# A change to a kernel

A Trainium2 kernel in raw Bass. Each change is traced through the code before it is run; then its result is given, and at the end why.

## The inputs

From the reference program:

~~~python
kernel_name = 'mk_conv_seq_d1_conv_nhwc96_fe286c'
_drawn_inputs = setup_inputs
def setup_inputs(seed: int = 0):
    np.random.seed(seed)
    _w = jnp.asarray
    def _rec_inputs():
        import jax
        import jax.numpy as jnp
        _gk = jax.random.key(seed)
        x = -9.26e-05 + 0.9999 * jax.random.normal(jax.random.fold_in(_gk, 1), (8, 512, 96, 96), jnp.float32)
        return x
    x = _rec_inputs()
    def _L0_conv_setup():
        import jax, jax.numpy as jnp
        import numpy as np
        B, C, H, W = (8, 512, 96, 96)
        CQ = C // 8
        NEG = jnp.float32(1e+30)
        ks = jax.random.split(jax.random.key(seed), 8)
        s = 0.05
        return {'x': jax.random.normal(ks[0], (B, C, H, W), jnp.float32), 'Wq': jax.random.normal(ks[1], (CQ, C), jnp.float32) * s, 'bq': jnp.zeros((CQ,), jnp.float32), 'Wk': jax.random.normal(ks[2], (CQ, C), jnp.float32) * s, 'bk': jnp.zeros((CQ,), jnp.float32), 'Wv': jax.random.normal(ks[3], (C, C), jnp.float32) * s, 'bv': jnp.zeros((C,), jnp.float32), 'gamma': jnp.full((1,), 0.1, jnp.float32)}
    _L0_conv_all = _L0_conv_setup()
    _L0_conv_in = {k: v for k, v in _L0_conv_all.items() if k in ('Wq', 'bq', 'Wk', 'bk', 'Wv', 'bv', 'gamma', )}
    del _L0_conv_all
    return {
        "x": x,
        "L0_conv_Wq": _L0_conv_in["Wq"],
        "L0_conv_bq": _L0_conv_in["bq"],
        "L0_conv_Wk": _L0_conv_in["Wk"],
        "L0_conv_bk": _L0_conv_in["bk"],
        "L0_conv_Wv": _L0_conv_in["Wv"],
        "L0_conv_bv": _L0_conv_in["bv"],
        "L0_conv_gamma": _L0_conv_in["gamma"],
    }
def setup_inputs(seed=0):
    import zlib
    import numpy as np
    out = dict(_drawn_inputs(seed))
    spreads = {'L0_conv_bq': (0.0, 0.321), 'L0_conv_bk': (0.0, 0.8), 'L0_conv_bv': (0.0, 0.8)}
    factors = {}
    for name, (base, spread) in spreads.items():
        noise = np.random.default_rng([zlib.crc32(name.encode()), seed]).standard_normal(out[name].shape)
        drawn = base * np.exp(spread * noise) if base else spread * noise
        out[name] = jnp.asarray(drawn.astype(out[name].dtype))
    for name, factor in factors.items():
        out[name] = (out[name] * factor).astype(out[name].dtype)
    return out
~~~

## The kernel

This version passes the check below. Parts that the changes do not touch are left out, as marked.

~~~python
from contextlib import ExitStack
import concourse.bass as bass
from concourse import mybir
ALU = mybir.AluOpType
ACT = mybir.ActivationFunctionType
AX_X = mybir.AxisListType.X
AX_XY = mybir.AxisListType.XY
F32 = mybir.dt.float32
F32R = mybir.dt.float32r
P = 128
N = 96
POS = N * N
ROWS = 4
CP = ROWS * N
CHUNKS = N // ROWS
ERING = 4
PRING = 3
PRING_C = 4
PIECE = 2
PIECES = N // PIECE
CRING = 6
RRING = 3
CBANKS = 4
RBANKS = 4
BLOCK = 32
BLOCKS = N // BLOCK
A_FIRST, A_LAST = 6, 17
B_FIRST, B_LAST = 18, 22
B_EACH = 5
def a_chunks(n):
    return [2 * (n - A_FIRST), 2 * (n - A_FIRST) + 1] if A_FIRST <= n <= A_LAST else []
def b_groups(n):
    first = (n - B_FIRST) * B_EACH
    return list(range(first, min(first + B_EACH, CHUNKS))) if B_FIRST <= n <= B_LAST else []
def out_slot(n):
    return n % (CHUNKS - 1)
def criss_cross_attention(nc, x, x_col, x_row, wqk_t, wv_t, bqk, bv, gamma, out):
    B = x.shape[0]
    C = wv_t.shape[0]
    CT = C // P
    CQ = wqk_t.shape[1] // 2
    assert x.shape[1] == CHUNKS and x.shape[2] == P and x.shape[3] == CT * CP and 2 * CQ == P
    HALVES = 2
    halves = [slice(h * CT // HALVES, (h + 1) * CT // HALVES) for h in range(HALVES)]
    SLOT = CT * CP
    e_dram = nc.dram_tensor("e_scratch", (2, B, CHUNKS, BLOCKS, N, ROWS * BLOCK), F32, kind="Internal").ap()
    ctx = ExitStack()
    with ctx:
        def sb(name, shape, dt=F32, at=None):
            return (at or ctx).enter_context(nc.sbuf_tensor(name, shape, dt))
        def sem(name):
            return ctx.enter_context(nc.semaphore(name))
        with ExitStack() as s1:
            XA = sb("XA", [P, 2, CT, CP], F32, s1)
            Sx = sb("Sx", [P, 2, CT, CP], F32R, s1)
            E = sb("E", [P, ERING, CP], F32, s1)
            KQ = sb("KQ", [P, POS], F32, s1)
            Kg = sb("Kg", [P, 2, CP], F32, s1)
            st = sb("st", [P, 4, N], F32, s1)
            mx_c = sb("mx_c", [P, N], F32, s1)
            zs_c = sb("zs_c", [P, N], F32, s1)
        with ExitStack() as s2:
            sb("below_first", [P, 12, CT, CP], F32, s2)
            XA_first = sb("XA_first", [P, 2, CT, CP], F32, s2)
            Sx_first = sb("Sx_first", [P, 2, CT, CP], F32R, s2)
            raw_v = sb("raw_v", [P, CT, C], F32, s2)
            raw_qk = sb("raw_qk", [P, CT, P], F32, s2)
        Y = sb("Y", [P, CHUNKS + 1, CT, CP])
        SX_SLOTS, E_SLOT, KQ_SLOT, KG_SLOT = (2, 3), 4, 5, 11
        Wv_hi = sb("Wv_hi", [P, CT, C], F32R)
        Wv_lo = sb("Wv_lo", [P, CT, C], F32R)
        Wqk_hi = sb("Wqk_hi", [P, CT, P], F32R)
        Wqk_lo = sb("Wqk_lo", [P, CT, P], F32R)
        XT_r = sb("XT_r", [P, RRING, PIECE, C])
        with ExitStack() as s3:
            XT_c = sb("XT_c", [P, CRING - RRING, PIECE, C], F32, s3)
        Sy = sb("Sy", [P, 2, CT, CP], F32R)
        Pe = sb("Pe", [N, PRING, CP])
        Pt = sb("Pt", [P, 2, CP])
        Q = sb("Q", [P, 2, CP])
        with ExitStack() as s4:
            mx_r = sb("mx_r", [N, N], F32, s4)
            zs_r = sb("zs_r", [N, N], F32, s4)
        F = sb("F", [N, 2, BLOCKS, N])
        ident = sb("ident", [N, N])
        bqk_sb = sb("bqk_sb", [P, 1])
        gamma_sb = sb("gamma_sb", [P, 1])
        bv_sb = sb("bv_sb", [P, CT])
        bank = [ctx.enter_context(nc.psum_tensor(f"bank{i}", [P, 512], F32)) for i in range(8)]
        oc_ps, or_ps, proj_ps = (*bank[0:3], bank[5]), (bank[7], *bank[0:3]), bank[3:5]
        ec_ps, st_ps = bank[5:7], bank[7][0:N, 0:2 * N].rearrange("p (k n) -> p k n", k=2)
        f_ps = (bank[6][0:N, 0:BLOCKS * N], bank[7][0:N, 2 * N:(2 + BLOCKS) * N])
        def xa(a, m):
            return XA_first[:, m % 4 - 2, :, :] if a == 0 and m % 4 >= 2 else XA[:, m % 2, :, :]
        def sx(a, m):
            return Sx_first if a == 0 and m % 2 else Sx
        def split_halves(a):
            return halves if a else [halves[0], slice(CT // HALVES, CT - 1)]
        def qk_ps(a, m):
            return bank[3] if a == 0 and m % 2 else bank[5]
        def er_ps(a, m):
            return bank[4] if a == 0 and m % 2 else bank[6]
        def turns(a):
            return 2 if a == 0 else 1
        def mx(along):
            return mx_r[:, :] if along else mx_c[0:N, :]
        def zs(along):
            return zs_r[:, :] if along else zs_c[0:N, :]
        def weights(i):
            if i >= CHUNKS:
                return Pe[:, i % PRING, :]
            j = i % PRING_C
            return Pe[:, j, :] if j < PRING else Q[0:N, 0, :]
        def by_row(at):
            return at.rearrange("p (b r f) -> p r b f", b=BLOCKS, r=ROWS)
        def by_block(at):
            return at.rearrange("p (b r f) -> p b r f", b=BLOCKS, r=ROWS)
        def per_block(at):
            return at.rearrange("k (p q) -> k q p", q=BLOCKS).unsqueeze(2).to_broadcast((N, BLOCKS, BLOCKS, BLOCK))
        def column_piece(i):
            j = i % CRING
            return XT_r[:, j, :, :] if j < RRING else XT_c[:, j - RRING, :, :]
        wqk_in, wv_in, small_in = sem("wqk_in"), sem("wv_in"), sem("small_in")
        w_hi_made, w_lo_made, gbv_made = sem("w_hi_made"), sem("w_lo_made"), sem("gbv_made")
        ident_made, zeros_made = sem("ident_made"), sem("zeros_made")
        xt_zeroed, kg_zeroed = sem("xt_zeroed"), sem("kg_zeroed")
        xa_in = [sem(f"xa_in{j}") for j in range(2)]
        xa_first_in = [sem(f"xa_first_in{j}") for j in range(4)]
        x_hi_made, x_lo_made, x_half_used = sem("x_hi_made"), sem("x_lo_made"), sem("x_half_used")
        qk_summed, kq_evicted = sem("qk_summed"), sem("kq_evicted")
        q_gathered, k_gathered = sem("q_gathered"), sem("k_gathered")
        e_summed, e_maxed, e_shifted = sem("e_summed"), sem("e_maxed"), sem("e_shifted")
        e_exped, c_masked, z_summed = sem("e_exped"), sem("c_masked"), sem("z_summed")
        e_stored = [sem(f"e_stored{j}") for j in range(ERING)]
        st_turned, st_step, st_exped = sem("st_turned"), sem("st_step"), sem("st_exped")
        f_chooser, f_ready, f_turned, f_made = sem("f_chooser"), sem("f_ready"), sem("f_turned"), sem("f_made")
        p_in = [sem(f"p_in{j}") for j in range(PRING_C)]
        q_zeroed = sem("q_zeroed")
        p_scaled, p_turned = sem("p_scaled"), sem("p_turned")
        xtc_in = [sem(f"xtc_in{j}") for j in range(CRING)]
        xtr_in = [sem(f"xtr_in{j}") for j in range(RRING)]
        o_summed = sem("o_summed")
        c_moved_dve, c_moved_act, r_added = sem("c_moved_dve"), sem("c_moved_act"), sem("r_added")
        y_hi_made, y_lo_made, y_half_used = sem("y_hi_made"), sem("y_lo_made"), sem("y_half_used")
        proj_summed, out_made = sem("proj_summed"), sem("out_made")
        xres_in = [sem(f"xres_in{j}") for j in range(2)]
        out_stored, last_stored = [sem(f"out_stored{j}") for j in range(2)], sem("last_stored")
        by_dma = (*xa_in, *xa_first_in, *e_stored, *p_in, *xtc_in, *xtr_in, *xres_in, *out_stored, last_stored)
# ... lines 149 to 152 left out
        START = {**{s: 16 for s in by_dma}, **{s: 8 for s in (*by_pe, *by_act, *by_dve, *by_pool)}}
        def past(s, n):
            return n + START[s]
        def e_no(a, i):
            return a * (2 * CHUNKS) + i + 1
        def p_no(b, i):
            return b * (2 * CHUNKS) + i + 1
        def p_buffer(i):
            return i % PRING if i >= CHUNKS else i % PRING_C
        def p_loads(b, i):
            if p_buffer(i) == PRING:
                return b * (CHUNKS // PRING_C) + i // PRING_C + 1
            each = CHUNKS // PRING_C + CHUNKS // PRING
            return b * each + (CHUNKS // PRING_C + (i - CHUNKS) // PRING if i >= CHUNKS else i // PRING_C) + 1
        def o_no(b, i):
            return b * (2 * N) + i + 1
# ... lines 169 to 174 left out
        def e_landed(eng, a, i):
            eng.wait_ge(e_stored[i % ERING], past(e_stored[i % ERING], 16 * (a * (2 * CHUNKS // ERING) + i // ERING + 1)))
        def batches(eng, prologue, whole, last):
            prologue()
            for b in range(B - 1):
# ... lines 180 to 183 left out
        def _(sp):
# ... lines 185 to 192 left out
            def load_xa_first(m):
                if m >= 4:
                    sp.wait_ge(x_lo_made, past(x_lo_made, (m - 3) * HALVES))
                    sp.wait_ge(qk_summed, past(qk_summed, m - 3))
                sp.dma_start(xa(0, m).rearrange("p t n -> p (t n)"), x[0, m, :, :]).then_inc(xa_first_in[m % 4], 16)
            def store_row_energies(a, m):
                sp.wait_ge(e_exped, past(e_exped, e_no(a, m)))
                sp.dma_start(e_dram[1, a, m, :, :, :].rearrange("b i x -> i b x"),
                             E[0:N, m % ERING, :].rearrange("p (b x) -> p b x", b=BLOCKS))\
                    .then_inc(e_stored[m % ERING], 16)
            def store_column_energies(a, g):
                sp.wait_ge(c_masked, past(c_masked, a * CHUNKS + g + 1))
                sp.dma_start(e_dram[0, a, g, :, :, :].rearrange("b i x -> i b x"),
                             E[0:N, g % ERING, :].rearrange("p (b x) -> p b x", b=BLOCKS))\
                    .then_inc(e_stored[g % ERING], 16)
            def load_p(b, i):
                along, n = i // CHUNKS, i % CHUNKS
                if i == PRING:
                    sp.wait_ge(e_summed, past(e_summed, e_no(b, 2 * CHUNKS - 1)))
                else:
                    back = PRING_C if PRING < i < CHUNKS + PRING else PRING
                    sp.wait_ge(p_turned, past(p_turned, p_no(b, i - back)))
                e_landed(sp, b, n if along else CHUNKS + n)
                sp.dma_start(weights(i), e_dram[along, b, n, :, :, :].rearrange("b (p q) x -> (b p) (q x)", q=BLOCKS))\
                    .then_inc(p_in[p_buffer(i)], 16)
            def load_xtc(b, i):
                if i < RRING:
                    sp.wait_ge(o_summed, past(o_summed, o_no(b, -1)))
                elif i < CRING:
                    sp.wait_ge(proj_summed, past(proj_summed, b * (CHUNKS * CT)))
                else:
                    sp.wait_ge(o_summed, past(o_summed, o_no(b, (i - CRING) * PIECE + PIECE - 1)))
                sp.dma_start(column_piece(i)[0:N, :, :], x_col[b, :, i * PIECE:(i + 1) * PIECE, :])\
                    .then_inc(xtc_in[i % CRING], 16)
            def load_xtr(b, i):
                if i < RRING:
                    sp.wait_ge(o_summed, past(o_summed, o_no(b, (PIECES - CRING + i) * PIECE + PIECE - 1)))
                else:
                    sp.wait_ge(o_summed, past(o_summed, o_no(b, N + (i - RRING) * PIECE + PIECE - 1)))
                sp.dma_start(XT_r[0:N, i % RRING, :, :], x_row[b, :, i * PIECE:(i + 1) * PIECE, :])\
                    .then_inc(xtr_in[i % RRING], 16)
            def load_xres(b, n):
                if n in (0, CHUNKS - 1):
                    sp.wait_ge(x_lo_made, past(x_lo_made, min(b + (1 if n == 0 else 2), B) * CHUNKS * HALVES))
                    out_landed(sp, b - 1 if n == 0 else b, CHUNKS - 1 if n == 0 else 0)
                else:
                    sp.wait_ge(y_lo_made, past(y_lo_made, (b * CHUNKS + n) * HALVES))
                sp.dma_start(Y[:, out_slot(n), :, :].rearrange("p t n -> p (t n)"), x[b, n, :, :])\
                    .then_inc(xres_in[n % 2], 16)
            def store_out(b, n):
                sp.wait_ge(out_made, past(out_made, (b * CHUNKS + n + 1) * CT))
                sp.dma_start(out[b, n, :, :], Y[:, out_slot(n), :, :].rearrange("p t n -> p (t n)"))\
                    .then_inc(out_stored[n % 2], 16)
            def store_last(b, c):
                n = CHUNKS - 1
                sp.wait_ge(out_made, past(out_made, (b * CHUNKS + n) * CT + c + 1))
                sp.dma_start(out[b, n, :, c * CP:(c + 1) * CP], Y[:, out_slot(n), c, :]).then_inc(last_stored, 16)
            def first_loads(b):
                if b:
# ... lines 252 to 255 left out
            def column_stage(b):
                load_xtc(b, RRING)
                if b:
                    store_last(b - 1, CT - 1)
                load_p(b, PRING_C)
                for i in range(RRING + 1, CRING):
                    load_xtc(b, i)
                for g in range(CHUNKS):
                    if g + PRING_C + 1 < CHUNKS + PRING:
                        load_p(b, g + PRING_C + 1)
                    elif g == CHUNKS - 1:
                        load_p(b, CHUNKS + PRING)
                    for i in (2 * g + CRING, 2 * g + CRING + 1):
                        if i < PIECES:
                            load_xtc(b, i)
                        elif i < PIECES + RRING:
                            load_xtr(b, i - PIECES)
# ... lines 273 to 315 left out
            def prologue():
                sp.dma_start(raw_qk[:, :, :], wqk_t.rearrange("(t p) n -> p t n", p=P)).then_inc(wqk_in, 16)
                load_xa_first(0)
                sp.dma_start(bqk_sb[:, :], bqk).then_inc(small_in, 16)
                sp.dma_start(gamma_sb[:, :], gamma.to_broadcast((P, 1))).then_inc(small_in, 16)
                sp.dma_start(bv_sb[:, :], bv).then_inc(small_in, 16)
                for m in range(1, 4):
                    load_xa_first(m)
                sp.dma_start(raw_v[:, :, :], wv_t.rearrange("(t p) n -> p t n", p=P)).then_inc(wv_in, 16)
                for m in range(CHUNKS):
                    if m + 4 < CHUNKS:
                        load_xa_first(m + 4)
                    elif m + 4 < CHUNKS + RRING:
                        load_xtc(0, m + 4 - CHUNKS)
                    if m:
                        store_row_energies(0, m - 1)
                store_row_energies(0, CHUNKS - 1)
                for g in range(CHUNKS):
                    store_column_energies(0, g)
                    if g == CHUNKS // 3:
                        first_loads(0)
                load_p(0, PRING)
            def whole(b):
                column_stage(b)
                row_stage(b, True)
            def last(b):
                column_stage(b)
                row_stage(b, False)
            batches(sp, prologue, whole, last)
            for n in range(CHUNKS - 3, CHUNKS):
                out_landed(sp, B - 1, n)
        @block.gpsimd
        def _(pool):
            for s in by_pool:
                pool.sem_inc(s, START[s])
            def gather_k(a, g):
                if g == 0:
                    pool.wait_ge(kq_evicted, past(kq_evicted, (a + 1) * CHUNKS))
                    pool.wait_ge(kg_zeroed, a + 1)
                pool.wait_ge(e_summed, past(e_summed, e_no(a, CHUNKS + g - 2)))
                src = KQ[0:CQ, :].rearrange("p (h w) -> p w h", w=N)[:, g * ROWS:(g + 1) * ROWS, :]
                nc.gpsimd.tensor_copy(Kg[0:CQ, g % 2, :].rearrange("p (w h) -> p w h", w=ROWS), src)\
                    .then_inc(k_gathered, 1)
            def zero_kg(a, before=True):
                if before:
                    out_landed(pool, a - 1, KG_SLOT)
                    pool.wait_ge(p_scaled, past(p_scaled, p_no(a - 1, CHUNKS + B_FIRST + 3)))
                nc.gpsimd.memset(Kg[CQ:P, :, :], 0.0).then_inc(kg_zeroed, 1)
                pool.wait_ge(kg_zeroed, a + 1)
            def mask(a, g):
                pool.wait_ge(e_exped, past(e_exped, e_no(a, CHUNKS + g)))
                at = by_block(E[0:N, g % ERING, :])
                nc.gpsimd.affine_select(out=at, in_=at, compare_op=ALU.not_equal, fill=0.0, base=0,
                                        pattern=[[-BLOCK, BLOCKS], [0, ROWS], [-1, BLOCK]], channel_multiplier=1)\
                    .then_inc(c_masked, 1)
            def scale(b, i):
                along, n = i // CHUNKS, i % CHUNKS
                if n == 0:
                    pool.wait_ge(f_made, past(f_made, b * 2 + along + 1))
                pool.wait_ge(p_in[p_buffer(i)], past(p_in[p_buffer(i)], 16 * p_loads(b, i)))
                f = F[:, along, :, n * ROWS:(n + 1) * ROWS].unsqueeze(3).to_broadcast((N, BLOCKS, ROWS, BLOCK))
                at = by_block(weights(i))
                nc.gpsimd.tensor_tensor(at, at, f, ALU.mult).then_inc(p_scaled, 1)
            def zero_xt(b):
                pool.wait_ge(proj_summed, past(proj_summed, b * (CHUNKS * CT)))
                nc.gpsimd.memset(XT_c[N:P, :, :, :], 0.0).then_inc(xt_zeroed, 1)
            def column_stage(b):
                for i in range(PRING):
                    scale(b, i)
                zero_xt(b)
                for g in range(CHUNKS):
                    scale(b, g + PRING)
            def zero_q(b):
                pool.wait_ge(p_turned, past(p_turned, p_no(b, CHUNKS - 1)))
                pool.wait_ge(p_scaled, past(p_scaled, p_no(b, CHUNKS + 3)))
                nc.gpsimd.memset(Q[CQ:P, 0, :], 0.0).then_inc(q_zeroed, 1)
                pool.wait_ge(q_zeroed, b + 1)
            def row_stage(b, more):
                scale(b, CHUNKS + 3)
                if more:
                    zero_q(b)
                for n in range(CHUNKS):
                    b_now = b_groups(n) if more else []
                    if b_now and b_now[0] == 0:
                        zero_kg(b + 1)
                        gather_k(b + 1, 0)
                        gather_k(b + 1, 1)
                    for g in b_now[:3]:
                        if g + 2 < CHUNKS:
                            gather_k(b + 1, g + 2)
                        mask(b + 1, g)
                    if n + 4 < CHUNKS:
                        scale(b, CHUNKS + n + 4)
                    for g in b_now[3:]:
                        if g + 2 < CHUNKS:
                            gather_k(b + 1, g + 2)
                        mask(b + 1, g)
            def prologue():
                nc.gpsimd.memset(ident[:, :], 0.0).then_inc(ident_made, 1)
                pool.wait_ge(ident_made, 1)
                nc.gpsimd.affine_select(out=ident[:, :], in_=ident[:, :], compare_op=ALU.not_equal, fill=1.0,
                                        base=0, pattern=[[-1, N]], channel_multiplier=1).then_inc(ident_made, 1)
                pool.wait_ge(ident_made, 2)
                nc.gpsimd.memset(Q[CQ:P, :, :], 0.0).then_inc(zeros_made, 1)
                pool.wait_ge(zeros_made, 1)
                nc.gpsimd.memset(Pt[N:P, :, :], 0.0).then_inc(zeros_made, 1)
                nc.gpsimd.memset(XT_r[N:P, :, :, :], 0.0).then_inc(zeros_made, 1)
                pool.wait_ge(zeros_made, 3)
                zero_kg(0, before=False)
                gather_k(0, 0)
                gather_k(0, 1)
                for g in range(CHUNKS):
                    if g + 2 < CHUNKS:
                        gather_k(0, g + 2)
                    mask(0, g)
            def whole(b):
                column_stage(b)
                row_stage(b, True)
            def last(b):
                column_stage(b)
                row_stage(b, False)
            batches(pool, prologue, whole, last)
        @block.scalar
        def _(act):
# ... lines 440 to 464 left out
            def exponentials(a, i):
                act.wait_ge(e_shifted, past(e_shifted, e_no(a, i)))
                at = E[0:N, i % ERING, :]
                nc.scalar.activation(at, at, ACT.Exp).then_inc(e_exped, 1)
            def gather_q(a, g):
                if g == 0:
# ... lines 471 to 475 left out
            def move_column(b, i):
                act.wait_ge(o_summed, past(o_summed, o_no(b, i)))
                to = Y[:, 1:, :, :].rearrange("p n t (r w) -> p t n r w", w=N)[:, :, :, :, i]
                nc.scalar.activation(to, oc_ps[i % CBANKS][:, 0:CT * N].rearrange("p (t n r) -> p t n r", t=CT, r=ROWS),
                                     ACT.Copy).then_inc(c_moved_act, 1)
            def round_y(b, n):
                act.wait_ge(r_added, past(r_added, b * N + (n + 1) * ROWS))
                if n == 0:
                    act.wait_ge(o_summed, past(o_summed, o_no(b, N - 1)))
                for h, cts in enumerate(halves):
                    if h == 0:
                        act.wait_ge(y_half_used, past(y_half_used, b * CHUNKS + n))
                    else:
                        act.wait_ge(proj_summed, past(proj_summed, (b * CHUNKS + n) * CT))
                    nc.scalar.activation(Sy[:, 0, cts, :], Y[:, n + 1, cts, :], ACT.Copy).then_inc(y_hi_made, 1)
            def choose_factors(a):
                act.wait_ge(e_summed, past(e_summed, e_no(a, 2 * CHUNKS - 1)))
                nc.scalar.activation(Kg[0:N, 0, 0:BLOCKS * N].rearrange("k (q b p) -> k q b p", q=BLOCKS, b=BLOCKS),
                                     per_block(ident[:, :]), ACT.Copy).then_inc(f_chooser, 1)
            def factors(a):
                act.wait_ge(st_step, a * 7 + 3)
                nc.scalar.activation(st[0:N, 1:3, :], st[0:N, 1:3, :], ACT.Exp).then_inc(st_exped, 1)
            def column_stage(b):
                for j in range(2):
                    out_landed(act, b - 1, CHUNKS - 3 + j)
                act.wait_ge(y_lo_made, past(y_lo_made, b * CHUNKS * HALVES))
                for i in range(ERING):
                    e_landed(act, b, 2 * CHUNKS - ERING + i)
                act.wait_ge(f_made, past(f_made, b * 2 + 2))
                for g in range(CHUNKS):
                    move_column(b, g * ROWS + 1)
                    move_column(b, g * ROWS + 3)
            def row_stage(b, more):
                round_y(b, 0)
                for n in range(CHUNKS):
                    a_now = a_chunks(n) if more else []
                    b_now = b_groups(n) if more else []
                    if a_now:
                        evict_kq(b + 1, a_now[0])
                        round_x(b + 1, a_now[1])
                        exponentials(b + 1, a_now[0])
                        evict_kq(b + 1, a_now[1])
                    if more and n + 1 == A_FIRST:
                        round_x(b + 1, 0)
                    if a_now and a_now[1] + 1 < CHUNKS:
                        round_x(b + 1, a_now[1] + 1)
                    if b_now and b_now[0] == 0:
                        gather_q(b + 1, 0)
                        gather_q(b + 1, 1)
                    for g in b_now[:3]:
                        if g + 2 < CHUNKS:
                            gather_q(b + 1, g + 2)
                        exponentials(b + 1, CHUNKS + g)
                    if n + 1 < CHUNKS:
                        round_y(b, n + 1)
                    if a_now:
                        exponentials(b + 1, a_now[1])
                    for g in b_now[3:]:
                        if g + 2 < CHUNKS:
                            gather_q(b + 1, g + 2)
                        exponentials(b + 1, CHUNKS + g)
                if more:
                    choose_factors(b + 1)
                    factors(b + 1)
            def prologue():
                act.wait_ge(wqk_in, 16)
                nc.scalar.activation(Wqk_hi[:, :, :], raw_qk[:, :, :], ACT.Copy).then_inc(w_hi_made, 1)
                round_x(0, 0)
                round_x(0, 1)
                act.wait_ge(small_in, 48)
                for m in range(CHUNKS):
                    evict_kq(0, m, before=False)
                    if m + 2 < CHUNKS:
                        round_x(0, m + 2)
                    if m:
                        exponentials(0, m - 1)
                exponentials(0, CHUNKS - 1)
                gather_q(0, 0)
                gather_q(0, 1)
                for g in range(CHUNKS):
                    if g + 2 < CHUNKS:
                        gather_q(0, g + 2)
                    exponentials(0, CHUNKS + g)
                act.wait_ge(ident_made, 2)
                choose_factors(0)
                factors(0)
            def whole(b):
                column_stage(b)
                row_stage(b, True)
            def last(b):
                column_stage(b)
                row_stage(b, False)
            batches(act, prologue, whole, last)
        @block.vector
        def _(dve):
# ... lines 571 to 581 left out
            def shift(a, i, before=True):
# ... lines 583 to 587 left out
                if i == CHUNKS and before:
                    out_landed(dve, a - 1, KG_SLOT)
                nc.vector.tensor_reduce(m, ps, AX_X, ALU.max).then_inc(e_maxed, 1)
                if i == 0 and before:
                    out_landed(dve, a - 1, E_SLOT)
# ... lines 593 to 605 left out
            def factors(a, before=True):
                dve.wait_ge(st_turned, a + 1)
                dve.wait_ge(e_maxed, past(e_maxed, e_no(a, 2 * CHUNKS - 1)))
                if before:
                    out_landed(dve, a - 1, KG_SLOT)
                nc.vector.tensor_tensor(st[0:N, 0, :], st_ps[:, 0, :], mx(0), ALU.max).then_inc(st_step, 1)
                dve.wait_ge(st_step, a * 7 + 1)
                nc.vector.tensor_tensor(st[0:N, 1, :], mx(0), st[0:N, 0, :], ALU.subtract).then_inc(st_step, 1)
                nc.vector.tensor_tensor(st[0:N, 2, :], st_ps[:, 0, :], st[0:N, 0, :], ALU.subtract).then_inc(st_step, 1)
            def factors_of_columns(a):
                steps = a * 7
                dve.wait_ge(st_exped, a + 1)
                nc.vector.tensor_tensor(st[0:N, 3, :], st_ps[:, 1, :], st[0:N, 2, :], ALU.mult).then_inc(st_step, 1)
                dve.wait_ge(z_summed, past(z_summed, e_no(a, 2 * CHUNKS - 1)))
                nc.vector.tensor_tensor(st[0:N, 0, :], st[0:N, 1, :], zs(0), ALU.mult).then_inc(st_step, 1)
                dve.wait_ge(st_step, steps + 5)
                nc.vector.tensor_tensor(st[0:N, 0, :], st[0:N, 0, :], st[0:N, 3, :], ALU.add).then_inc(st_step, 1)
                nc.vector.tensor_scalar(st[0:N, 1:3, :], st[0:N, 1:3, :], gamma_sb[0:N, 0:1], None, ALU.mult)
                dve.wait_ge(st_step, steps + 6)
                nc.vector.reciprocal(st[0:N, 3, :], st[0:N, 0, :]).then_inc(st_step, 1)
                dve.wait_ge(st_step, steps + 7)
                nc.vector.tensor_tensor(st[0:N, 1, :], st[0:N, 1, :], st[0:N, 3, :], ALU.mult).then_inc(f_ready, 1)
            def factors_of_rows(a):
                nc.vector.tensor_tensor(
                    Kg[0:N, 1, 0:BLOCKS * N].rearrange("k (q b p) -> k q b p", q=BLOCKS, b=BLOCKS),
                    per_block(st[0:N, 2, :]), per_block(st[0:N, 3, :]), ALU.mult).then_inc(f_ready, 1)
            def take_factors(a, along):
                dve.wait_ge(f_turned, a * 2 + along + 1)
                dve.wait_ge(p_scaled, past(p_scaled, p_no(a, -1)))
                nc.vector.tensor_copy(F[:, along, :, :], f_ps[along].rearrange("p (q n) -> p q n", q=BLOCKS))\
                    .then_inc(f_made, 1)
            def turn(b, i):
                dve.wait_ge(p_scaled, past(p_scaled, p_no(b, i)))
                dve.wait_ge(o_summed, past(o_summed, o_no(b, (i - 2) * ROWS + ROWS - 1)))
                nc.vector.transpose(Pt[0:N, i % 2, :].rearrange("j (r p q) -> j q r p", r=ROWS, q=BLOCKS),
                                    by_block(weights(i))).then_inc(p_turned, 1)
            def move_column(b, i):
                dve.wait_ge(o_summed, past(o_summed, o_no(b, i)))
                to = Y[:, 1:, :, :].rearrange("p n t (r w) -> p t n r w", w=N)[:, :, :, :, i]
                nc.vector.tensor_copy(to, oc_ps[i % CBANKS][:, 0:CT * N].rearrange("p (t n r) -> p t n r", t=CT, r=ROWS))\
                    .then_inc(c_moved_dve, 1)
            def add_row(b, n, r):
                i = n * ROWS + r
                dve.wait_ge(o_summed, past(o_summed, o_no(b, N + i)))
                at = Y[:, n + 1, :, r * N:(r + 1) * N]
                nc.vector.tensor_tensor(at, or_ps[i % RBANKS][:, 0:CT * N].rearrange("p (t n) -> p t n", t=CT), at,
                                        ALU.add).then_inc(r_added, 1)
            def finish(b, n, c):
                dve.wait_ge(proj_summed, past(proj_summed, (b * CHUNKS + n) * CT + c + 1))
                if c == 0:
                    j = n % 2
                    dve.wait_ge(xres_in[j], past(xres_in[j], 16 * (b * (CHUNKS // 2) + n // 2 + 1)))
                at = Y[:, out_slot(n), c, :]
                nc.vector.scalar_tensor_tensor(at, proj_ps[c % 2][:, 0:CP], bv_sb[:, c:c + 1], at,
                                               op0=ALU.add, op1=ALU.add).then_inc(out_made, 1)
            def column_stage(b):
                take_factors(b, 1)
                for j in range(2):
                    out_landed(dve, b - 1, CHUNKS - 3 + j)
                for i in range(ERING):
                    e_landed(dve, b, 2 * CHUNKS - ERING + i)
                for g in range(CHUNKS):
                    turn(b, g + 1)
                    move_column(b, g * ROWS)
                    move_column(b, g * ROWS + 2)
# ... lines 671 to 745 left out
            def prologue():
                dve.wait_ge(w_hi_made, 1)
                nc.vector.tensor_tensor(Wqk_lo[:, :, :], raw_qk[:, :, :], Wqk_hi[:, :, :].bitcast(F32),
                                        ALU.subtract).then_inc(w_lo_made, 1)
                low_x(0, 0)
                low_x(0, 1)
                for m in range(CHUNKS):
                    if m + 2 < CHUNKS:
                        low_x(0, m + 2)
                    shift(0, m, before=False)
                    if m:
                        sum_z(0, m - 1)
                sum_z(0, CHUNKS - 1)
                dve.wait_ge(wv_in, 16)
                nc.vector.tensor_copy(Wv_hi[:, :, :], raw_v[:, :, :]).then_inc(w_hi_made, 1)
                dve.wait_ge(w_hi_made, 2)
                nc.vector.tensor_tensor(Wv_lo[:, :, :], raw_v[:, :, :], Wv_hi[:, :, :].bitcast(F32), ALU.subtract)\
                    .then_inc(w_lo_made, 1)
                dve.wait_ge(small_in, 48)
                nc.vector.tensor_scalar(bv_sb[:, :], bv_sb[:, :], gamma_sb[:, 0:1], None, ALU.mult)\
                    .then_inc(gbv_made, 1)
                dve.wait_ge(gbv_made, 1)
                for g in range(CHUNKS):
                    shift(0, CHUNKS + g, before=False)
                    if g:
                        sum_z(0, CHUNKS + g - 1)
                sum_z(0, 2 * CHUNKS - 1)
                factors(0, before=False)
                factors_of_columns(0)
                factors_of_rows(0)
                take_factors(0, 0)
                turn(0, 0)
            def whole(b):
                column_stage(b)
                row_stage(b, True)
            def last(b):
                column_stage(b)
                row_stage(b, False)
            batches(dve, prologue, whole, last)
        @block.tensor
        def _(pe):
            for s in by_pe:
                pe.sem_inc(s, START[s])
            def project_kq(a, m):
                ps = qk_ps(a, m)
                pe.wait_ge(kq_evicted, past(kq_evicted, a * CHUNKS + m + 1 - turns(a)))
                if m == 0:
                    pe.wait_ge(f_made, past(f_made, a * 2))
                for ct in range(CT):
                    if ct % (CT // HALVES) == 0:
                        pe.wait_ge(x_lo_made, past(x_lo_made, (a * CHUNKS + m) * HALVES + ct // (CT // HALVES) + 1))
                    if a == 0 and ct == CT - 1:
                        last = nc.tensor.matmul(ps[:, 0:CP], raw_qk[:, ct, :], xa(a, m)[:, ct, :], start=False, stop=True)
                        continue
                    for n, (w, lo) in enumerate(((Wqk_hi, 0), (Wqk_hi, 1), (Wqk_lo, 0))):
                        last = nc.tensor.matmul(ps[:, 0:CP], w[:, ct, :], sx(a, m)[:, lo, ct, :],
                                                start=(ct == 0 and n == 0), stop=(ct == CT - 1 and n == 2))
                    if ct == CT // HALVES - 1:
                        last.then_inc(x_half_used, 1)
                last.then_inc(qk_summed, 1)
            def row_energies(a, m):
                pe.wait_ge(kq_evicted, past(kq_evicted, a * CHUNKS + m + 1))
# ... lines 808 to 810 left out
                for r in range(ROWS):
                    last = nc.tensor.matmul(er_ps(a, m)[0:N, r * N:(r + 1) * N], Q[:, m % 2, r * N:(r + 1) * N],
                                            KQ[:, m * CP + r * N:m * CP + (r + 1) * N], start=True, stop=True)
                last.then_inc(e_summed, 1)
            def column_energies(a, g):
                pe.wait_ge(q_gathered, past(q_gathered, a * CHUNKS + g + 1))
                pe.wait_ge(k_gathered, past(k_gathered, a * CHUNKS + g + 1))
                pe.wait_ge(e_shifted, past(e_shifted, e_no(a, CHUNKS + g - 2)))
                for r in range(ROWS):
                    last = nc.tensor.matmul(ec_ps[g % 2][0:N, r * N:(r + 1) * N], Q[:, g % 2, r * N:(r + 1) * N],
                                            Kg[:, g % 2, r * N:(r + 1) * N], start=True, stop=True)
                last.then_inc(e_summed, 1)
            def turn_stats(a):
                pe.wait_ge(z_summed, past(z_summed, e_no(a, CHUNKS - 1)))
                pe.wait_ge(r_added, past(r_added, a * N))
                nc.tensor.transpose(st_ps[:, 0, :], mx(1), ident[:, :])
                nc.tensor.transpose(st_ps[:, 1, :], zs(1), ident[:, :]).then_inc(st_turned, 1)
            def turn_factors(a, along):
                pe.wait_ge(f_ready, a * 2 + along + 1)
                if not along:
                    pe.wait_ge(f_chooser, a + 1)
                for q in range(BLOCKS):
                    last = nc.tensor.matmul(f_ps[along][:, q * N:(q + 1) * N], Kg[0:N, along, q * N:(q + 1) * N],
                                            ident[:, :] if along else st[0:N, 1, :], start=True, stop=True)
                last.then_inc(f_turned, 1)
            def attend_column(b, g, r):
                i = g * ROWS + r
                j, u = i // PIECE, i % PIECE
                if r == 0:
                    pe.wait_ge(p_turned, past(p_turned, p_no(b, g)))
                if u == 0:
                    pe.wait_ge(xtc_in[j % CRING],
                               past(xtc_in[j % CRING], 16 * (b * (PIECES // CRING) + j // CRING + 1)))
                moved = c_moved_act if r % 2 else c_moved_dve
                pe.wait_ge(moved, past(moved, b * (N // 2) + (i - CBANKS) // 2 + 1))
                for ct in range(CT):
                    last = nc.tensor.matmul(oc_ps[i % CBANKS][:, ct * N:(ct + 1) * N],
                                            column_piece(j)[:, u, ct * P:(ct + 1) * P], Pt[:, g % 2, r * N:(r + 1) * N],
                                            start=True, stop=True)
                last.then_inc(o_summed, 1)
            def attend_row(b, n, r):
                i = n * ROWS + r
                j, u = i // PIECE, i % PIECE
                if r == 0:
                    pe.wait_ge(p_turned, past(p_turned, p_no(b, CHUNKS + n)))
                if u == 0:
                    pe.wait_ge(xtr_in[j % RRING],
                               past(xtr_in[j % RRING], 16 * (b * (PIECES // RRING) + j // RRING + 1)))
                if i == 0:
# ... lines 860 to 865 left out
                for ct in range(CT):
                    last = nc.tensor.matmul(or_ps[i % RBANKS][:, ct * N:(ct + 1) * N],
                                            XT_r[:, j % RRING, u, ct * P:(ct + 1) * P],
                                            Pt[:, n % 2, r * N:(r + 1) * N], start=True, stop=True)
                last.then_inc(o_summed, 1)
            def project(b, n, c):
                pe.wait_ge(out_made, past(out_made, (b * CHUNKS + n) * CT + c - 1))
                at = slice(c * P, (c + 1) * P)
                for ct in range(CT):
                    if c == 0 and ct % (CT // HALVES) == 0:
                        pe.wait_ge(y_lo_made, past(y_lo_made, (b * CHUNKS + n) * HALVES + ct // (CT // HALVES) + 1))
                    for k, (w, lo) in enumerate(((Wv_hi, 0), (Wv_hi, 1), (Wv_lo, 0))):
                        last = nc.tensor.matmul(proj_ps[c % 2][:, 0:CP], w[:, ct, at], Sy[:, lo, ct, :],
                                                start=(ct == 0 and k == 0), stop=(ct == CT - 1 and k == 2))
                    if c == CT - 1 and ct == CT // HALVES - 1:
                        last.then_inc(y_half_used, 1)
                last.then_inc(proj_summed, 1)
            def column_stage(b):
                pe.wait_ge(r_added, past(r_added, b * N))
                for g in range(CHUNKS):
                    for r in range(ROWS):
                        if g * ROWS + r == RRING * PIECE:
                            pe.wait_ge(xt_zeroed, b + 1)
                        attend_column(b, g, r)
            def row_stage(b, more):
                for n in range(2):
                    for r in range(ROWS):
                        attend_row(b, n, r)
                for n in range(CHUNKS):
                    a_now = a_chunks(n) if more else []
                    b_now = b_groups(n) if more else []
                    turn_now = more and n == CHUNKS - 1
                    if a_now:
                        project_kq(b + 1, a_now[0])
                    project(b, n, 0)
                    if a_now:
                        row_energies(b + 1, a_now[0])
                    if b_now:
                        column_energies(b + 1, b_now[0])
                    if more and n == CHUNKS - 2:
                        turn_stats(b + 1)
                    project(b, n, 1)
                    if a_now:
                        project_kq(b + 1, a_now[1])
                    if b_now:
                        column_energies(b + 1, b_now[1])
                    project(b, n, 2)
                    if a_now:
                        row_energies(b + 1, a_now[1])
                    if b_now:
                        column_energies(b + 1, b_now[2])
                    if turn_now:
                        turn_factors(b + 1, 0)
                    project(b, n, 3)
                    if turn_now:
                        turn_factors(b + 1, 1)
                    if n + 2 < CHUNKS:
                        attend_row(b, n + 2, 0)
                        attend_row(b, n + 2, 1)
                    if b_now:
                        column_energies(b + 1, b_now[3])
                    if n + 2 < CHUNKS:
                        attend_row(b, n + 2, 2)
                        attend_row(b, n + 2, 3)
                    for g in b_now[4:]:
                        column_energies(b + 1, g)
            def prologue():
                pe.wait_ge(w_lo_made, 1)
                project_kq(0, 0)
                pe.wait_ge(zeros_made, 3)
                for m in range(CHUNKS):
                    if m + 1 < CHUNKS:
                        project_kq(0, m + 1)
                    row_energies(0, m)
                for g in range(CHUNKS):
                    column_energies(0, g)
                pe.wait_ge(w_lo_made, 2)
                pe.wait_ge(ident_made, 2)
                turn_stats(0)
                turn_factors(0, 0)
                turn_factors(0, 1)
            def whole(b):
                column_stage(b)
                row_stage(b, True)
            def last(b):
                column_stage(b)
                row_stage(b, False)
            batches(pe, prologue, whole, last)
def kernel(**inputs):
    import numpy as np
# ... lines 956 to 959 left out
    B, C, H, W = x.shape
# ... lines 961 to 972 left out
    args = [nc.dram_tensor(f"in_{k}", a.shape, F32, kind="ExternalInput").ap() for k, a in arrays.items()]
    out = nc.dram_tensor("out", arrays["x"].shape, F32, kind="ExternalOutput").ap()
# ... lines 975 to 979 left out
~~~

## The check

Each version is built for the chip and then run in the instruction-level simulator with its race detector on. The run must end, and the outputs must be finite and agree with the reference within bounds. A version can fail by a data race, a semaphore race, a deadlock, NaN or inf, wrong values, a read of memory that it has not written, or a refusal by the build. The simulator fills memory that was never written with NaN and refuses most reads of bytes that still belong to an earlier tile.

## Change 1, to the kernel above

~~~diff
--- before.py
+++ after.py
@@ -24,6 +24,7 @@
 RBANKS = 4
 BLOCK = 32
 BLOCKS = N // BLOCK
+COPIES = P // BLOCK
 A_FIRST, A_LAST = 6, 17
 B_FIRST, B_LAST = 18, 22
 B_EACH = 5
@@ -75,13 +76,13 @@
         with ExitStack() as s3:
             XT_c = sb("XT_c", [P, CRING - RRING, PIECE, C], F32, s3)
         Sy = sb("Sy", [P, 2, CT, CP], F32R)
-        Pe = sb("Pe", [N, PRING, CP])
+        Pe = sb("Pe", [P, PRING, CP])
         Pt = sb("Pt", [P, 2, CP])
         Q = sb("Q", [P, 2, CP])
         with ExitStack() as s4:
             mx_r = sb("mx_r", [N, N], F32, s4)
             zs_r = sb("zs_r", [N, N], F32, s4)
-        F = sb("F", [N, 2, BLOCKS, N])
+        F = sb("F", [P, 2, BLOCKS, N])
         ident = sb("ident", [N, N])
         bqk_sb = sb("bqk_sb", [P, 1])
         gamma_sb = sb("gamma_sb", [P, 1])
@@ -89,7 +90,7 @@
         bank = [ctx.enter_context(nc.psum_tensor(f"bank{i}", [P, 512], F32)) for i in range(8)]
         oc_ps, or_ps, proj_ps = (*bank[0:3], bank[5]), (bank[7], *bank[0:3]), bank[3:5]
         ec_ps, st_ps = bank[5:7], bank[7][0:N, 0:2 * N].rearrange("p (k n) -> p k n", k=2)
-        f_ps = (bank[6][0:N, 0:BLOCKS * N], bank[7][0:N, 2 * N:(2 + BLOCKS) * N])
+        f_ps = (bank[6][:, 0:BLOCKS * N], bank[7][:, 2 * N:(2 + BLOCKS) * N])
         def xa(a, m):
             return XA_first[:, m % 4 - 2, :, :] if a == 0 and m % 4 >= 2 else XA[:, m % 2, :, :]
         def sx(a, m):
@@ -110,20 +111,22 @@
             if i >= CHUNKS:
                 return Pe[:, i % PRING, :]
             j = i % PRING_C
-            return Pe[:, j, :] if j < PRING else Q[0:N, 0, :]
+            return Pe[:, j, :] if j < PRING else Q[:, 0, :]
+        def keys(i):
+            return slice(0, N) if p_buffer(i) % 2 else slice(BLOCK, P)
         def by_row(at):
             return at.rearrange("p (b r f) -> p r b f", b=BLOCKS, r=ROWS)
         def by_block(at):
             return at.rearrange("p (b r f) -> p b r f", b=BLOCKS, r=ROWS)
         def per_block(at):
-            return at.rearrange("k (p q) -> k q p", q=BLOCKS).unsqueeze(2).to_broadcast((N, BLOCKS, BLOCKS, BLOCK))
+            return at.rearrange("k (p q) -> k q p", q=BLOCKS).unsqueeze(2).to_broadcast((N, BLOCKS, COPIES, BLOCK))
         def column_piece(i):
             j = i % CRING
             return XT_r[:, j, :, :] if j < RRING else XT_c[:, j - RRING, :, :]
         wqk_in, wv_in, small_in = sem("wqk_in"), sem("wv_in"), sem("small_in")
         w_hi_made, w_lo_made, gbv_made = sem("w_hi_made"), sem("w_lo_made"), sem("gbv_made")
         ident_made, zeros_made = sem("ident_made"), sem("zeros_made")
-        xt_zeroed, kg_zeroed = sem("xt_zeroed"), sem("kg_zeroed")
+        kg_zeroed = sem("kg_zeroed")
         xa_in = [sem(f"xa_in{j}") for j in range(2)]
         xa_first_in = [sem(f"xa_first_in{j}") for j in range(4)]
         x_hi_made, x_lo_made, x_half_used = sem("x_hi_made"), sem("x_lo_made"), sem("x_half_used")
@@ -213,7 +216,7 @@
                     back = PRING_C if PRING < i < CHUNKS + PRING else PRING
                     sp.wait_ge(p_turned, past(p_turned, p_no(b, i - back)))
                 e_landed(sp, b, n if along else CHUNKS + n)
-                sp.dma_start(weights(i), e_dram[along, b, n, :, :, :].rearrange("b (p q) x -> (b p) (q x)", q=BLOCKS))\
+                sp.dma_start(weights(i)[keys(i), :], e_dram[along, b, n, :, :, :].rearrange("b (p q) x -> (b p) (q x)", q=BLOCKS))\
                     .then_inc(p_in[p_buffer(i)], 16)
             def load_xtc(b, i):
                 if i < RRING:
@@ -222,14 +225,14 @@
                     sp.wait_ge(proj_summed, past(proj_summed, b * (CHUNKS * CT)))
                 else:
                     sp.wait_ge(o_summed, past(o_summed, o_no(b, (i - CRING) * PIECE + PIECE - 1)))
-                sp.dma_start(column_piece(i)[0:N, :, :], x_col[b, :, i * PIECE:(i + 1) * PIECE, :])\
+                sp.dma_start(column_piece(i)[keys(i * PIECE // ROWS), :, :], x_col[b, :, i * PIECE:(i + 1) * PIECE, :])\
                     .then_inc(xtc_in[i % CRING], 16)
             def load_xtr(b, i):
                 if i < RRING:
                     sp.wait_ge(o_summed, past(o_summed, o_no(b, (PIECES - CRING + i) * PIECE + PIECE - 1)))
                 else:
                     sp.wait_ge(o_summed, past(o_summed, o_no(b, N + (i - RRING) * PIECE + PIECE - 1)))
-                sp.dma_start(XT_r[0:N, i % RRING, :, :], x_row[b, :, i * PIECE:(i + 1) * PIECE, :])\
+                sp.dma_start(XT_r[keys(CHUNKS + i * PIECE // ROWS), i % RRING, :, :], x_row[b, :, i * PIECE:(i + 1) * PIECE, :])\
                     .then_inc(xtr_in[i % RRING], 16)
             def load_xres(b, n):
                 if n in (0, CHUNKS - 1):
@@ -323,6 +326,8 @@
                     load_xa_first(m)
                 sp.dma_start(raw_v[:, :, :], wv_t.rearrange("(t p) n -> p t n", p=P)).then_inc(wv_in, 16)
                 for m in range(CHUNKS):
+                    if m + 4 == CHUNKS:
+                        sp.wait_ge(zeros_made, 4)
                     if m + 4 < CHUNKS:
                         load_xa_first(m + 4)
                     elif m + 4 < CHUNKS + RRING:
@@ -373,16 +378,12 @@
                 if n == 0:
                     pool.wait_ge(f_made, past(f_made, b * 2 + along + 1))
                 pool.wait_ge(p_in[p_buffer(i)], past(p_in[p_buffer(i)], 16 * p_loads(b, i)))
-                f = F[:, along, :, n * ROWS:(n + 1) * ROWS].unsqueeze(3).to_broadcast((N, BLOCKS, ROWS, BLOCK))
+                f = F[:, along, :, n * ROWS:(n + 1) * ROWS].unsqueeze(3).to_broadcast((P, BLOCKS, ROWS, BLOCK))
                 at = by_block(weights(i))
                 nc.gpsimd.tensor_tensor(at, at, f, ALU.mult).then_inc(p_scaled, 1)
-            def zero_xt(b):
-                pool.wait_ge(proj_summed, past(proj_summed, b * (CHUNKS * CT)))
-                nc.gpsimd.memset(XT_c[N:P, :, :, :], 0.0).then_inc(xt_zeroed, 1)
             def column_stage(b):
                 for i in range(PRING):
                     scale(b, i)
-                zero_xt(b)
                 for g in range(CHUNKS):
                     scale(b, g + PRING)
             def zero_q(b):
@@ -418,9 +419,12 @@
                 pool.wait_ge(ident_made, 2)
                 nc.gpsimd.memset(Q[CQ:P, :, :], 0.0).then_inc(zeros_made, 1)
                 pool.wait_ge(zeros_made, 1)
-                nc.gpsimd.memset(Pt[N:P, :, :], 0.0).then_inc(zeros_made, 1)
-                nc.gpsimd.memset(XT_r[N:P, :, :, :], 0.0).then_inc(zeros_made, 1)
+                nc.gpsimd.memset(Pe[:, :, :], 0.0).then_inc(zeros_made, 1)
+                pool.wait_ge(zeros_made, 2)
+                nc.gpsimd.memset(XT_r[:, :, :, :], 0.0).then_inc(zeros_made, 1)
                 pool.wait_ge(zeros_made, 3)
+                nc.gpsimd.memset(XT_c[:, :, :, :], 0.0).then_inc(zeros_made, 1)
+                pool.wait_ge(zeros_made, 4)
                 zero_kg(0, before=False)
                 gather_k(0, 0)
                 gather_k(0, 1)
@@ -490,7 +494,7 @@
                     nc.scalar.activation(Sy[:, 0, cts, :], Y[:, n + 1, cts, :], ACT.Copy).then_inc(y_hi_made, 1)
             def choose_factors(a):
                 act.wait_ge(e_summed, past(e_summed, e_no(a, 2 * CHUNKS - 1)))
-                nc.scalar.activation(Kg[0:N, 0, 0:BLOCKS * N].rearrange("k (q b p) -> k q b p", q=BLOCKS, b=BLOCKS),
+                nc.scalar.activation(Kg[0:N, 0, :].rearrange("k (q b p) -> k q b p", q=BLOCKS, b=COPIES),
                                      per_block(ident[:, :]), ACT.Copy).then_inc(f_chooser, 1)
             def factors(a):
                 act.wait_ge(st_step, a * 7 + 3)
@@ -627,7 +631,7 @@
                 nc.vector.tensor_tensor(st[0:N, 1, :], st[0:N, 1, :], st[0:N, 3, :], ALU.mult).then_inc(f_ready, 1)
             def factors_of_rows(a):
                 nc.vector.tensor_tensor(
-                    Kg[0:N, 1, 0:BLOCKS * N].rearrange("k (q b p) -> k q b p", q=BLOCKS, b=BLOCKS),
+                    Kg[0:N, 1, :].rearrange("k (q b p) -> k q b p", q=BLOCKS, b=COPIES),
                     per_block(st[0:N, 2, :]), per_block(st[0:N, 3, :]), ALU.mult).then_inc(f_ready, 1)
             def take_factors(a, along):
                 dve.wait_ge(f_turned, a * 2 + along + 1)
@@ -637,7 +641,7 @@
             def turn(b, i):
                 dve.wait_ge(p_scaled, past(p_scaled, p_no(b, i)))
                 dve.wait_ge(o_summed, past(o_summed, o_no(b, (i - 2) * ROWS + ROWS - 1)))
-                nc.vector.transpose(Pt[0:N, i % 2, :].rearrange("j (r p q) -> j q r p", r=ROWS, q=BLOCKS),
+                nc.vector.transpose(Pt[:, i % 2, :].rearrange("j (r p q) -> j q r p", r=ROWS, q=BLOCKS),
                                     by_block(weights(i))).then_inc(p_turned, 1)
             def move_column(b, i):
                 dve.wait_ge(o_summed, past(o_summed, o_no(b, i)))
@@ -830,7 +834,7 @@
                 if not along:
                     pe.wait_ge(f_chooser, a + 1)
                 for q in range(BLOCKS):
-                    last = nc.tensor.matmul(f_ps[along][:, q * N:(q + 1) * N], Kg[0:N, along, q * N:(q + 1) * N],
+                    last = nc.tensor.matmul(f_ps[along][:, q * N:(q + 1) * N], Kg[0:N, along, q * P:(q + 1) * P],
                                             ident[:, :] if along else st[0:N, 1, :], start=True, stop=True)
                 last.then_inc(f_turned, 1)
             def attend_column(b, g, r):
@@ -884,8 +888,6 @@
                 pe.wait_ge(r_added, past(r_added, b * N))
                 for g in range(CHUNKS):
                     for r in range(ROWS):
-                        if g * ROWS + r == RRING * PIECE:
-                            pe.wait_ge(xt_zeroed, b + 1)
                         attend_column(b, g, r)
             def row_stage(b, more):
                 for n in range(2):
@@ -932,7 +934,7 @@
             def prologue():
                 pe.wait_ge(w_lo_made, 1)
                 project_kq(0, 0)
-                pe.wait_ge(zeros_made, 3)
+                pe.wait_ge(zeros_made, 1)
                 for m in range(CHUNKS):
                     if m + 1 < CHUNKS:
                         project_kq(0, m + 1)
~~~

### Trace

1. Hunks in order.
 - `COPIES = P // BLOCK` = 4.
 - `Pe` and `F` go from 96 to 128 partitions, and `f_ps` covers 128 partitions of banks 6 and 7.
 - `weights` returns `Q[:, 0, :]` for buffer 3. `keys(i)` is new: rows 0:96 for an odd buffer, 32:128 for an even one. `per_block` broadcasts to 4 copies.
 - `xt_zeroed` is removed with `zero_xt` and PE's wait on it.
 - `load_p`, `load_xtc` and `load_xtr` write at `keys(...)`.
 - SP waits `zeros_made` 4 at m = 20.
 - `scale` broadcasts over P.
 - The prologue memsets all of `Pe`, `XT_r` and `XT_c`; the memset of `Pt[N:P]` goes.
 - `choose_factors` and `factors_of_rows` fill 384 columns of `Kg`. `turn` covers 128 partitions. `turn_factors` takes 128 columns of `Kg`. PE's prologue wait drops from 3 to 1.

2. Key alignment. Do weights and x land on the same partitions? Column piece i calls `keys(i * PIECE // ROWS)` = `keys(i // 2)`, its chunk. Pieces 0 and 1 give chunk 0, buffer 0, rows 32:128. Pieces 6 and 7 give chunk 3, buffer 3, rows 0:96. Pieces 46 and 47 give chunk 23, buffer 3, rows 0:96. For rows, piece i gives `keys(24 + i // 2)`: n = 0 uses buffer 0 (32:128), n = 1 buffer 1 (0:96), n = 23 buffer 47 % 3 = 2 (32:128). `load_p` calls `keys(i)` with the same index. The transpose works on 32×32 blocks, which the Trainium skill states for VectorE, so a 32-partition group stays in its group and Pt's partition is the key, shifted by 32 exactly as x is. The two sides agree.

3. The idle 32 partitions of the weights. Must they be exactly zero on every trip? A buffer's parity never changes, so `Pe` slots 0 and 2 always leave 0:32 idle and slot 1 leaves 96:128 idle. `memset(Pe[:, :, :], 0.0)` writes them once. `scale` multiplies zero by F in place, which stays zero if F is finite there. Buffer 3 is `Q[:, 0, :]` with rows 0:96 loaded; rows 96:128 lie inside `memset(Q[CQ:P, :, :], 0.0)`, and `zero_q` writes zero over 64:128 again after `p_turned` of i = 23. The visible code writes nothing nonzero there; the writes in `gather_q` and `evict_kq` are partly left out, but the PE contraction in `row_energies` over all 128 rows of Q already depends on 64:128 being zero.

4. F on 128 partitions. Partition c*32+p should hold the factor of query 3p+q for each q. `per_block` splits the columns as `(p q)` and repeats along b, so the chooser does not depend on b: four identical copies, correct under either shift. Sizes: 3*4*32 = 384 = CP, so `Kg[0:N, 0, :]` fits. `turn_factors` slices `q*128:(q+1)*128`, last 256:384. The output is [128, 96] at q*96, 288 columns in all; bank 7 reaches column 480 of 512. All four quadrants are written and `take_factors` copies all 128, so F is finite in 96:128 before `scale` waits on `f_made`.

5. Do the extra `Kg` columns 288:384 collide with pending reads? `choose_factors` waits for `e_summed` of the last column energies, PE's last read of Kg. `factors_of_rows` follows DVE's wait on `e_maxed` for that same index. Bytes stay inside Kg, at 67584 to 70656 in Y's slot 11. The old users of that slot are waited for by the same instructions as for columns 0:288.

6. PSUM quadrant 3 of banks 6 and 7 is newly involved. The skill says two engines on one bank and quadrant collide. Bank 7 also serves `or_ps[0]` on all partitions; `turn_stats` waits `r_added` of a*N, so DVE has finished those reads before `turn_factors`. `st_ps` is read before `f_ready`, which `turn_factors` awaits. Bank 6 is written after energies whose readers gate `f_ready`. The attend_row lines that guard its i == 0 are left out; PE's column stage reaches them only after `p_turned`, which DVE raises in `turn` calls later than `take_factors(b, 1)`. Ordered.

7. Idle partitions of x. Zero weights cancel any finite number, but NaN would survive. `XT_r` and `XT_c` are memset whole before SP passes `zeros_made` 4, at m = 20, ahead of `load_xtc(0, 0)`. PE's `xtc_in` wait carries that order. In a later batch `XT_c` aliases `Sy`: s3 closes before Sy is allocated, and both are 12288 B (3*2*512*4 and 2*4*384*4). Idle rows then hold rounded and residual y, finite and completely written. Has PE an order behind those writes? `project` waited `y_lo_made`, and the low part is taken from the high one (low_y is left out), so the earlier projections already read these same bytes.

8. With `zero_xt` gone, what ordered its users? DMA loads of pieces 3 to 5 wait `proj_summed` b*96, covering PE's last reads of Sy. In the other direction `round_y` at n = 0 waits `o_summed` of N-1, covering PE's wider use of XT_c. Both remaining directions are closed.

9. Could a `load_p` DMA overtake the Pe memset? SP's earliest `load_p` calls come through `first_loads(0)` at g = 8, after the m = 20 wait in program order, and the DMA is issued only after it. `scale` on Pool runs after `wait_ge(zeros_made, 4)`. Reuse: `load_p` waits `p_turned` of i-3 or i-4, DVE's last read of all 128 rows.

10. `zeros_made`: Pool alone raises it, 1 for Q, 2 for Pe, 3 for XT_r, 4 for XT_c, a wait after each, so no count is ambiguous. PE's wait of 1 covers Q; Kg's zeros reach PE through `k_gathered`, as `zero_kg` waits before `gather_k`. Pt needs no zeros: `turn` writes all 128 rows before `p_turned`. These memsets wait on no other engine, so SP's new wait cannot close a cycle. The bare `xt_zeroed` waits show it was not among the started semaphores, though that list is left out.

11. Legality and space. Engine operands start at partition 0 or 64; only DMAs start at 32. The allocator reserves bytes on all 128 partitions, so widening Pe and F costs nothing. The 4-D patterns keep their rank.

12. Weighing: no fault remains. The riskiest new access is PE reading the idle rows of `XT_c` in later batches, closed by `wait_ge(y_lo_made, ...)` in `project` together with the zero rows of Pe and Q. The forecast is a pass, with residual doubt in the left-out lines.

Verdict before the run: it passes the check (chance of passing: 87 in 100).

### Result

The version read memory that it had not written, or went out of bounds.

~~~text
RuntimeError: Attempt to read data for sbuf tensor XT_c (id: 25) accessed memory that's potentially conflicting with
  - Sy (line 51, 
~~~

## Trying a fix

The message, cut after `Sy (line 51, `, refuses a read of `XT_c` on bytes that still belong to `Sy`. `Sy` takes the bytes that `s3` releases. After `row_stage(0)` writes `Sy`, pieces 3 to 5 of the next batch reload only rows 0:96 of slot 0 (chunk 1) and 32:128 of slots 1 and 2 (chunk 2). `attend_column` reads all 128 rows. Removing `zero_xt(b)` set this off: the prologue memset runs once. A repair can write the idle rows, 96:128 of slot 0 and 0:32 of slots 1 and 2, through `XT_c` every batch, after `proj_summed` and before PE's piece 3. Zeroing only these avoids ordering against the loads. Later pieces find idle rows already written through `XT_c`; `XT_r` and `Pe` share no bytes with `Sy`.

~~~diff
--- before.py
+++ after.py
@@ -127,5 +127,5 @@
         w_hi_made, w_lo_made, gbv_made = sem("w_hi_made"), sem("w_lo_made"), sem("gbv_made")
         ident_made, zeros_made = sem("ident_made"), sem("zeros_made")
-        kg_zeroed = sem("kg_zeroed")
+        xt_zeroed, kg_zeroed = sem("xt_zeroed"), sem("kg_zeroed")
         xa_in = [sem(f"xa_in{j}") for j in range(2)]
         xa_first_in = [sem(f"xa_first_in{j}") for j in range(4)]
@@ -382,7 +382,12 @@
                 at = by_block(weights(i))
                 nc.gpsimd.tensor_tensor(at, at, f, ALU.mult).then_inc(p_scaled, 1)
+            def zero_xt(b):
+                pool.wait_ge(proj_summed, past(proj_summed, b * (CHUNKS * CT)))
+                nc.gpsimd.memset(XT_c[N:P, 0, :, :], 0.0).then_inc(xt_zeroed, 1)
+                nc.gpsimd.memset(XT_c[0:BLOCK, 1:, :, :], 0.0).then_inc(xt_zeroed, 1)
             def column_stage(b):
                 for i in range(PRING):
                     scale(b, i)
+                zero_xt(b)
                 for g in range(CHUNKS):
                     scale(b, g + PRING)
@@ -889,4 +894,6 @@
                 for g in range(CHUNKS):
                     for r in range(ROWS):
+                        if g * ROWS + r == RRING * PIECE:
+                            pe.wait_ge(xt_zeroed, 2 * (b + 1))
                         attend_column(b, g, r)
             def row_stage(b, more):
~~~

Every idle byte of pieces 3 to 5 is rewritten through `XT_c` after the last projection, and PE waits for both memsets at column 6. The loads touch disjoint rows until piece 9, which waits for PE's use of piece 3. The place and waits match the passing kernel, so a new deadlock is improbable. The count of 2 per batch is the new risk, along with a later fault in left-out lines that this stop hid. A pass is likely. Chance of passing: 88 in 100.

The patched version failed with a data race.

~~~text
RaceCondition: Serialization hazard (Pool instruction with Q7 core 6 writing SBUF partitions 96-111 then Pool instruction with Q7 core 0 writing SBUF partitions 96-111): the earlier instruction is Pool instruction #63 and engine Pool is only synchronized with Pool instructions through #60 when the current instruction issues; two Q7 cores both reading, or both writing, the same 16 SBUF partitions at the same time can corrupt data and hang the Pool engine (seen on trn2 hardware). Make the Pool engine wait for the earlier instruction's completion before it issues the current one.
Earlier instruction:
I-4902 :  PL TensorTensor wait:S[p_in2]>=32 out=[dt.float32@Pe_set+768:[[1152, 128], [1, 384]]] in=[dt.float32@Pe_set+768:[[1152, 128], [1, 384]], dt.float32@F_set+8:[[576, 128], [96, 3], [1, 4], [0, 32]]] op=AluOpType.mult  update:S[p_scaled]++1
Current instruction:
[cut]
~~~

### A second try, on top of the first

The first cause stands, but the patch fell short on the Pool engine. The message, cut at the current instruction, names a `TensorTensor` on `Pe` waiting `p_in2` for 32: `scale(0, 2)`. Change 1 widened it to 128 partitions, so core 6 writes 96-111. The next Pool write starting at 96 is `memset(XT_c[N:P, 0, ...])`, whose core 0 writes 96-111, as cores count from the start partition. Pool is synchronized only through #60, so scales 0 to 2 are open. The old 96-row scales never touched those rows. `scale(b, 3)` meets the same hazard after the memset. Waits are needed on both sides. `zero_kg` and `zero_q`, starting at 64, already have both; the second memset starts at 0 and matches.

~~~diff
--- before.py
+++ after.py
@@ -384,6 +384,8 @@
             def zero_xt(b):
                 pool.wait_ge(proj_summed, past(proj_summed, b * (CHUNKS * CT)))
+                pool.wait_ge(p_scaled, past(p_scaled, p_no(b, PRING - 1)))
                 nc.gpsimd.memset(XT_c[N:P, 0, :, :], 0.0).then_inc(xt_zeroed, 1)
                 nc.gpsimd.memset(XT_c[0:BLOCK, 1:, :, :], 0.0).then_inc(xt_zeroed, 1)
+                pool.wait_ge(xt_zeroed, 2 * (b + 1))
             def column_stage(b):
                 for i in range(PRING):
~~~

`p_no(b, 2)` counts every scale issued before `zero_xt`, and the wait for both `xt_zeroed` increments separates the memset at 96 from `scale(b, 3)`. Both waits are on work Pool has already issued, so neither can deadlock. Masks and gathers start at 0 and stay below 96. A second fault in later batches, which this stop at batch 0 kept unseen, is the remaining risk; on the printed waits a pass is likely. Chance of passing: 87 in 100.

The patched version passed the check.

The pass confirms that both reported faults are gone; the patched version was not run on a chip. It cures them, at the price of the one-time clear that the change wanted, and Pool waits again for `proj_summed` each batch. The two new Pool waits were not tried singly. With `zero_xt(0)` back, the prologue's memset of `XT_c` looks redundant. "The place and waits match the passing kernel" is false: PE then waited for `b + 1`.

## Why change 1 failed

The check's rule decides the first fault: most reads of bytes that still belong to another tile are refused, this matmul's among them, whatever they hold. In the passing kernel the loads wrote rows 0:96 and `zero_xt` wrote 96:128 under the name `XT_c` in every batch. Change 1 dropped the second write and moved the loads of pieces 4 and 5 to 32:128, so that their rows 0:32 were no longer rewritten either.

The second rule is that Pool counts its cores from the operand's start partition.

On a chip the printed code gives those rows finite y, ordered through `y_lo_made`, against exactly zero weights, so only the checker objects. Not run.

The trace in hindsight. Step 7 came upon the very access: it noted the shared bytes and that "Idle rows then hold rounded and residual y, finite and completely written." It then tested only NaN and ordering, and assumed that finite, ordered bytes are readable under either name. Step 8 asked only what `zero_xt` ordered, not what it wrote. Step 12 repeated the closure.

The second fault came with the first repair. It put a memset that starts at partition 96 behind scales that the change had widened to 128 partitions. The patched version waits on both sides of it.

Two smaller slips. Step 9 says `load_p` waits `p_turned` of i-3 or i-4, but `i == PRING` waits `e_summed`. Step 7 also omits that column slot 3 changes its idle rows (piece 3 leaves 96:128, piece 9 leaves 0:32), where old x remains, finite and already `XT_c`.

To carry over. When a per-batch clear of a buffer that shares bytes with another tensor becomes a one-time clear, list for the second batch which rows the reader touches that nobody has rewritten under that buffer's name. Zero weights make stale finite bytes harmless to the sum, yet this check still refuses the read while the bytes belong to another tensor.
